# A change to a kernel

A Trainium2 kernel in Tile for eight cores. Each change is traced through the code before it is run; then its result is given, and at the end why.

## The inputs

From the reference program:

~~~python
kernel_name = 'mk_seq_postln_d1_jaxref_r4_f91004'
_drawn_inputs = setup_float32
def setup_float32(seed: int=0):
    np.random.seed(seed)
    _w = jnp.asarray
    def _L0_attn_setup():
        import jax, jax.numpy as jnp
        import numpy as np
        B_SZ, L, D, N, R = (2, 512, 512, 128, 128)
        key = jax.random.key(0)
        ks = jax.random.split(key, 8)
        s = lambda k, shape: jax.random.normal(k, shape, jnp.float32) * 0.02
        return {'x': jax.random.normal(ks[0], (B_SZ, L, D), jnp.float32), 'norm_w': jnp.ones((D,), jnp.float32), 'select_proj_w': s(ks[1], (D, D)), 'select_proj_b': jnp.zeros((D,), jnp.float32), 'select_gate': jnp.ones((D,), jnp.float32), 'x_proj_w': s(ks[2], (R + 2 * N, D)), 'dt_proj_w': s(ks[3], (D, R)), 'dt_proj_b': jnp.zeros((D,), jnp.float32), 'A_log': s(ks[4], (D, N)), 'D_param': jnp.ones((D,), jnp.float32), 'out_proj_w': s(ks[5], (D, D))}
    _L0_attn_in = _L0_attn_setup()
    def _L0_ffn_setup():
        import jax, jax.numpy as jnp
        import numpy as np
        DIM_IN = 512
        DIM_HIDDEN = 2048
        key = jax.random.key(0)
        k_x, k_g, k_u, k_d = jax.random.split(key, 4)
        s_in = 1.0 / np.sqrt(DIM_IN)
        s_hid = 1.0 / np.sqrt(DIM_HIDDEN)
        x = jax.random.normal(k_x, (4, 512, DIM_IN), dtype=jnp.float32)
        w_gate = jax.random.uniform(k_g, (DIM_HIDDEN, DIM_IN), jnp.float32, -s_in, s_in)
        w_up = jax.random.uniform(k_u, (DIM_HIDDEN, DIM_IN), jnp.float32, -s_in, s_in)
        w_down = jax.random.uniform(k_d, (DIM_IN, DIM_HIDDEN), jnp.float32, -s_hid, s_hid)
        return {'x': x, 'w_gate': w_gate, 'w_up': w_up, 'w_down': w_down}
    _L0_ffn_in = _L0_ffn_setup()
    _d = {'L0_attn_x': _L0_attn_in['x'], 'L0_attn_norm_w': _L0_attn_in['norm_w'], 'L0_attn_select_proj_w': _L0_attn_in['select_proj_w'], 'L0_attn_select_proj_b': _L0_attn_in['select_proj_b'], 'L0_attn_select_gate': _L0_attn_in['select_gate'], 'L0_attn_x_proj_w': _L0_attn_in['x_proj_w'], 'L0_attn_dt_proj_w': _L0_attn_in['dt_proj_w'], 'L0_attn_dt_proj_b': _L0_attn_in['dt_proj_b'], 'L0_attn_A_log': _L0_attn_in['A_log'], 'L0_attn_D_param': _L0_attn_in['D_param'], 'L0_attn_out_proj_w': _L0_attn_in['out_proj_w'], 'L0_ffn_w_gate': _L0_ffn_in['w_gate'], 'L0_ffn_w_up': _L0_ffn_in['w_up'], 'L0_ffn_w_down': _L0_ffn_in['w_down']}
    _x0 = _d['L0_attn_x']
    _d['L0_attn_x'] = jax.random.normal(jax.random.fold_in(jax.random.key(0), 1), (2, 1024, 512), dtype=_x0.dtype)
    del _x0
    return _d
def setup_float32(seed=0):
    import zlib
    import numpy as np
    out = dict(_drawn_inputs(seed))
    spreads = {'L0_attn_norm_w': (1.0, 0.2),
     'L0_attn_select_proj_b': (0.0, 0.8),
     'L0_attn_select_gate': (1.0, 0.6),
     'L0_attn_dt_proj_b': (0.0, 0.8),
     'L0_attn_D_param': (1.0, 0.2)}
    factors = {'L0_attn_dt_proj_w': 8.0, 'L0_attn_A_log': 38.692}
    for name, (base, spread) in spreads.items():
        noise = np.random.default_rng([zlib.crc32(name.encode()), seed]).standard_normal(out[name].shape)
        drawn = base * np.exp(spread * noise) if base else spread * noise
        out[name] = jnp.asarray(drawn.astype(out[name].dtype))
    for name, factor in factors.items():
        out[name] = (out[name] * factor).astype(out[name].dtype)
    return out
def setup_inputs():
    return {k: jnp.asarray(v).astype(jnp.bfloat16) for k, v in setup_float32(0).items()}
~~~

## The kernel

This version passes the check below.

~~~python
import concourse.bass as bass
from concourse import mybir
from concourse.kernels.custom_comms.mesh import tile_mesh_allgather_device, tile_mesh_alltoall_device
AF = mybir.ActivationFunctionType
ALU = mybir.AluOpType
F32 = mybir.dt.float32
BF = mybir.dt.bfloat16
PSUM = bass.MemoryType.PSUM
DRAM = bass.MemoryType.DRAM
L = 1024
NCH = 16
GROUP = [list(range(8))]
def input_shard_spec():
    q = ("core_b", "hbm")
    return {
        "L0_attn_dt_proj_w": (q, None),
        "L0_attn_dt_proj_b": (q,),
        "L0_attn_A_log": (q, None),
        "L0_attn_D_param": (q,),
    }
def kernel(tc, ins, outs):
    nc = tc.nc
    out = outs[0]
    M, A = ALU.mult, ALU.add
    x = ins["L0_attn_x"]
    pid = nc.partition_id()
    b = pid // 4
    q = pid % 4
    sg = dict(skip_group_check=True)
    from contextlib import ExitStack
    with ExitStack() as es:
        E = es.enter_context
        P1 = E(tc.tile_pool(name="persist", bufs=1))
        chp = E(tc.tile_pool(name="chain", bufs=3, space=PSUM))
        exp_ = E(tc.tile_pool(name="ex", bufs=3, space=PSUM))
        ffp = E(tc.tile_pool(name="ff", bufs=1, space=PSUM))
        yp = E(tc.tile_pool(name="yp", bufs=1, space=PSUM))
        dp = E(tc.tile_pool(name="dscr", bufs=1, space=DRAM))
        def ch_tile(dt=F32):
            return chp.tile([128, 512], F32, name="ch", tag="ch") if dt == F32 else chp.tile([128, 1024], BF, name="chb", tag="ch")
        ident = P1.tile([128, 128], BF, name="ident")
        ones = P1.tile([128, 128], BF, name="ones")
        zer = P1.tile([128, 128], BF, name="zer")
        AM = P1.tile([128, 32, 128], BF, name="AM")
        dtm = P1.tile([128, 2, L], BF, name="dtm")
        dt2 = P1.tile([128, 4, 2, 32], BF, name="dt2")
        Cb = P1.tile([128, L], BF, name="Cb")
        ybase = P1.tile([128, L], BF, name="ybase")
        wgT = P1.tile([128, 4, 2048], BF, name="wgT")
        wuT = P1.tile([128, 4, 2048], BF, name="wuT")
        wdT = P1.tile([128, 16, 512], BF, name="wdT")
        woT = P1.tile([128, 4, 512], BF, name="woT")
        BT = P1.tile([128, 2, 8, 128], BF, name="BT")
        uT = P1.tile([128, 8, 128], BF, name="uT")
        eps6 = P1.tile([128, 1], F32, name="eps6")
        mhalf = P1.tile([64, 1], F32, name="mhalf")
        uD = [dp.tile([128, 32, 128], BF, name=f"uD{i}") for i in range(3)]
        ap_ = E(tc.tile_pool(name="ap", bufs=4))
        pap = E(tc.tile_pool(name="pap", bufs=2))
        winp = E(tc.tile_pool(name="win", bufs=2))
        wp = E(tc.tile_pool(name="wp", bufs=5))
        vmp = E(tc.tile_pool(name="vmp", bufs=2))
        hp = E(tc.tile_pool(name="hp", bufs=3))
        a_t, pa_t, U_t, ysb_t = {}, {}, {}, {}
        def load_u(tb):
            v = uD[tb % 3][0:32, :, :]
            for ul in range(4):
                r0 = 64 * (ul % 2) + 32 * (ul // 2)
                v = uD[tb % 3][r0:r0 + 32, :, :]
                nc.sync.dma_start(out=bass.AP(v.tensor, v.offset, [[32 * 128 + 128, 32], [1, 128]]), in_=uT[32 * ul:32 * ul + 32, tb, :])
            U = winp.tile([128, 32, 128], BF, name="U", tag="U")
            nc.sync.dma_start(out=U[:], in_=uD[tb % 3][:, :, :])
            U_t[tb] = U
        def e_bank(kind, c, h, rg, early=False):
            hr = slice(64 * h, 64 * h + 64)
            ex = ch_tile() if early else exp_.tile([128, 512], F32, name="ex", tag="ex")
            if kind == "a":
                R = 4
                rhs = dtm[hr, :, c * 64:(c + 1) * 64]
                dst = a_t[c][:]
            else:
                R = 8
                rhs = dt2[hr, c]
                dst = pa_t[c][:]
            exv = ex[:].rearrange("p (r s t) -> p r s t", r=R, s=2)
            dv = dst[:, :, 64 * h:64 * h + 64].rearrange("p t (s r) -> p r s t", s=2)[:, R * rg:R * rg + R]
            mm = [lambda r=r: nc.tensor.matmul(exv[:, r], AM[hr, R * rg + r, :], rhs, start=True, stop=True, **sg) for r in range(R)]
            return mm, lambda: nc.scalar.activation(dv, exv, AF.Exp)
        esched = {}
        for c in range(NCH):
            for rg in range(8):
                esched.setdefault(max(8 * c - 9 + rg, -1), []).append([("a", c, h, rg) for h in range(2)])
        for cc in range(4):
            for k in range(8):
                esched.setdefault(max(k - 2, -1) if cc == 0 else 32 * cc - 22 + 4 * k, []).append([("p", cc, k % 2, k // 2)])
        def e_step(s):
            for n, banks in enumerate(esched.get(s, ())):
                if s < 0:
                    yield
                for kind, c, h, rg in banks:
                    if kind == "a" and c not in a_t:
                        a_t[c] = ap_.tile([128, 64, 128], BF, name="a", tag="a")
                    if kind == "p" and c not in pa_t:
                        pa_t[c] = pap.tile([128, 32, 128], BF, name="pa", tag="pa")
                bs = [e_bank(*bk, early=s < 0 and n % 2 == 1) for bk in banks]
                for r in range(len(bs[0][0])):
                    for mm, _ in bs:
                        mm[r]()
                for _, ac in bs:
                    ac()
        es.enter_context(tc.manual_schedule(engines={mybir.EngineType.PE, mybir.EngineType.DVE, mybir.EngineType.Activation, mybir.EngineType.Pool, mybir.EngineType.SP}))
        pre_pool = tc.tile_pool(name="pre", bufs=1)
        pre = pre_pool.__enter__()
        xTo = pre.tile([128, L], BF, name="xTo")
        wsn = wdT[:, 8:12, :]
        wxn = wdT[:, 12:15, :]
        wdn = pre.tile([128, 128], BF, name="wdn")
        wsT = woT
        wxT = pre.tile([128, 4, 384], BF, name="wxT")
        wdtT = pre.tile([128, 128], BF, name="wdtT")
        wgf = wgT[:].rearrange("p k d -> p (k d)")
        xnt = wgf[:, 0:4096].rearrange("p (t d) -> p t d", t=8)
        xtk = wgf[:, 4096:8192].rearrange("p (t d) -> p t d", t=8)
        xnr = wuT[:, :, 0:L]
        xm = wuT[:, :, L:2 * L]
        zt = wdT[:, 0:8, :]
        HS = [slice(0, 512), slice(512, 1024)]
        nw = pre.tile([128, 4], BF, name="nw")
        sb = pre.tile([128, 4], BF, name="sb")
        sgt = pre.tile([128, 4], BF, name="sgt")
        nwo = pre.tile([128, 1], BF, name="nwo")
        dpb = pre.tile([128, 1], BF, name="dpb")
        Dp = pre.tile([128, 1], BF, name="Dp")
        al = pre.tile([128, 128], BF, name="al")
        nc.sync.dma_start(out=xtk[:, 0:4, :], in_=x[bass.ds(b, 1), 0:512, :].rearrange("o (t p) d -> p (o t) d", p=128))
        nc.scalar.dma_start(out=wsn, in_=ins["L0_attn_select_proj_w"].rearrange("(m p) d -> p m d", p=128))
        nc.sync.dma_start(out=xtk[:, 4:8, :], in_=x[bass.ds(b, 1), 512:1024, :].rearrange("o (t p) d -> p (o t) d", p=128))
        nc.scalar.dma_start(out=al[:], in_=ins["L0_attn_A_log"][:, :])
        nc.scalar.dma_start(out=wdn[:], in_=ins["L0_attn_dt_proj_w"][:, :])
        nc.sync.dma_start(out=wxn, in_=ins["L0_attn_x_proj_w"].rearrange("(m p) d -> p m d", p=128))
        nc.sync.dma_start_transpose(out=xTo[:], in_=x[bass.ds(b, 1), :, bass.ds(q * 128, 128)].rearrange("o t d -> (o t) d"))
        with nc.allow_non_contiguous_dma(reason="small vectors"):
            nc.gpsimd.dma_start(out=nw[:], in_=ins["L0_attn_norm_w"].rearrange("(k p) -> p k", p=128))
            nc.gpsimd.dma_start(out=sgt[:], in_=ins["L0_attn_select_gate"].rearrange("(k p) -> p k", p=128))
            nc.gpsimd.dma_start(out=sb[:], in_=ins["L0_attn_select_proj_b"].rearrange("(k p) -> p k", p=128))
        nc.scalar.preload_act_table_set("natural_log_exp_and_others")
        nc.vector.memset(ones[:], 1.0)
        nc.vector.memset(zer[:], 0.0)
        nc.vector.memset(eps6[:], 1e-6)
        nc.vector.memset(mhalf[:], -0.5)
        nc.gpsimd.memset(ident[:], 0.0)
        nc.gpsimd.affine_select(out=ident[:], in_=ident[:], compare_op=ALU.not_equal, fill=1.0, base=0, pattern=[[-1, 128]], channel_multiplier=1)
        with nc.allow_non_contiguous_dma(reason="small vectors"):
            nc.gpsimd.dma_start(out=dpb[:], in_=ins["L0_attn_dt_proj_b"].rearrange("(p o) -> p o", o=1))
            nc.gpsimd.dma_start(out=nwo[:], in_=ins["L0_attn_norm_w"][bass.ds(q * 128, 128)].rearrange("(p o) -> p o", o=1))
            nc.gpsimd.dma_start(out=Dp[:], in_=ins["L0_attn_D_param"].rearrange("(p o) -> p o", o=1))
        nc.gpsimd.memset(zt.rearrange("p a b -> p (a b)"), 0.0)
        for i in range(3):
            nc.sync.dma_start(out=uD[i][:, :, :].rearrange("p s d -> p (s d)"), in_=zt.rearrange("p a b -> p (a b)"))
        nc.gpsimd.memset(dtm[:], 0.0)
        nc.gpsimd.memset(dt2[:], 0.0)
        nc.gpsimd.memset(BT[:], 0.0)
        nwf = pre.tile([128, 4], F32, name="nwf")
        gtf = pre.tile([128, 4], F32, name="gtf")
        gb = pre.tile([128, 4], F32, name="gb")
        dpbf = pre.tile([128, 1], F32, name="dpbf")
        nwof = pre.tile([128, 1], F32, name="nwof")
        Df = pre.tile([128, 1], F32, name="Df")
        mask = pre.tile([128, 32], F32, name="mask")
        maskb = pre.tile([128, 32], BF, name="maskb")
        ss = pre.tile([128, 8], F32, name="ss")
        lns = pre.tile([128, 8], F32, name="lns")
        rst = pre.tile([128, 8], F32, name="rst")
        wu = exp_.tile([128, 512], F32, name="wu", tag="ex")
        nc.vector.memset(AM[:, 0:4, :].rearrange("p r n -> p (r n)"), 0.0)
        def filler(n):
            for _ in range(n):
                nc.tensor.matmul(wu[:], ones[:], AM[:, 0:4, :].rearrange("p r n -> p (r n)"), start=True, stop=True, **sg)
        ffuse = [False]
        def transpose_block(dst, srcs, on_act=False, scale=None):
            tp = ffp.tile([128, 1024], BF, name="tpf", tag="ff") if len(srcs) == 4 and ffuse[0] else ch_tile(BF)
            n = len(srcs) * 128
            for i, sr in enumerate(srcs):
                nc.tensor.transpose(tp[:, i * 128:(i + 1) * 128], sr, ident[:])
            if on_act:
                nc.scalar.activation(dst, tp[:, 0:n], AF.Copy)
            elif scale is None:
                nc.vector.tensor_copy(dst, tp[:, 0:n])
            else:
                nc.vector.tensor_scalar(dst, tp[:, 0:n], scale, None, M)
        filler(9)
        for t in range(8):
            junk = pre.tile([128, 512], BF, name="junk", tag="junk", bufs=2)
            if t % 2 == 0:
                nc.scalar.activation(junk[:], xtk[:, t, :], AF.Square, accum_out=ss[:, t:t + 1])
            else:
                nc.vector.scalar_tensor_tensor(junk[:], xtk[:, t, :], 1.0, xtk[:, t, :], M, M, accum_out=ss[:, t:t + 1])
            if t % 4 == 3:
                g = slice(t - 3, t + 1)
                nc.scalar.activation(lns[:, g], ss[:, g], AF.Ln, bias=eps6[:], scale=1.0 / 512)
                nc.scalar.activation(rst[:, g], lns[:, g], AF.Exp, scale=-0.5)
            if t == 3:
                nc.vector.tensor_copy(nwf[:], nw[:])
                for k in range(4):
                    transpose_block(wsT[:, k, :], [wsn[:, m, k * 128:(k + 1) * 128] for m in range(4)], scale=nwf[:, k:k + 1])
                filler(3)
                for tt in range(4):
                    nc.vector.tensor_scalar(xnt[:, tt, :], xtk[:, tt, :], rst[:, tt:tt + 1], None, M)
        an = pre.tile([128, 128], BF, name="an")
        nc.scalar.activation(an[:], al[:], AF.Exp)
        nc.vector.tensor_copy(gtf[:], sgt[:])
        nc.vector.tensor_tensor(gb[:], gtf[:], sb[:], M)
        def xn_transposes(h):
            for k in range(4):
                transpose_block(xnr[:, k, HS[h]], [xnt[:, t, k * 128:(k + 1) * 128] for t in range(4 * h, 4 * h + 4)], on_act=(h == 0 and k % 2 == 1))
        def select(h):
            for m in range(4):
                ps = ch_tile()
                for k in range(4):
                    nc.tensor.matmul(ps[:], wsT[:, k, m * 128:(m + 1) * 128], xnr[:, k, HS[h]], start=(k == 0), stop=(k == 3))
                nc.scalar.activation(xm[:, m, HS[h]], ps[:], AF.Sigmoid, bias=gb[:, m:m + 1], scale=gtf[:, m:m + 1])
                nc.vector.tensor_tensor(xm[:, m, HS[h]], xm[:, m, HS[h]], xnr[:, m, HS[h]], M)
        xn_transposes(0)
        for t in range(4, 8):
            nc.vector.tensor_scalar(xnt[:, t, :], xtk[:, t, :], rst[:, t:t + 1], None, M)
        select(0)
        xn_transposes(1)
        nc.vector.tensor_reduce(mask[:], ident[:].rearrange("p (k r) -> p r k", k=4), axis=mybir.AxisListType.X, op=A)
        nc.vector.tensor_scalar(maskb[:], mask[:], -1.0, None, M)
        for g in range(4):
            nc.gpsimd.tensor_tensor(AM[:, 8 * g:8 * g + 8, :], an[:].unsqueeze(1).broadcast_to([128, 8, 128]), maskb[:, 8 * g:8 * g + 8].unsqueeze(2).broadcast_to([128, 8, 128]), M)
        for dst, src in ((dpbf, dpb), (nwof, nwo), (Df, Dp)):
            nc.vector.tensor_copy(dst[:], src[:])
        select(1)
        for k in range(4):
            transpose_block(wxT[:, k, :], [wxn[:, m, k * 128:(k + 1) * 128] for m in range(3)], scale=nwf[:, k:k + 1])
        transpose_block(wdtT[:], [wdn[:]])
        Bb = pre.tile([128, L], BF, name="Bb")
        dtf = pre.tile([128, L], BF, name="dtf")
        uu = pre.tile([128, L], BF, name="uu")
        cbp = pre.tile([128, L], BF, name="cbp")
        def proj(j, h):
            ps = ch_tile()
            for k in range(4):
                nc.tensor.matmul(ps[:], wxT[:, k, j * 128:(j + 1) * 128], xm[:, k, HS[h]], start=(k == 0), stop=(k == 3))
            return ps
        drs = []
        for h in range(2):
            ps = proj(0, h)
            dr = pre.tile([128, 512], BF, name="dr", tag="dr", bufs=2)
            nc.vector.tensor_copy(dr[:], ps[:])
            drs.append(dr)
        nc.scalar.activation(Bb[:, HS[0]], proj(1, 0)[:], AF.Copy)
        for h in range(2):
            ps = ch_tile()
            nc.tensor.matmul(ps[:], wdtT[:], drs[h][:], start=True, stop=True)
            nc.scalar.activation(dtf[:, HS[h]], ps[:], AF.Softplus, bias=dpbf[:])
        def mk_dtm(h):
            for qd in range(4):
                rs_ = slice(32 * qd, 32 * qd + 32)
                nc.vector.tensor_copy(dtm[rs_, qd % 2, HS[h]], dtf[rs_, HS[h]])
        def mk_u(h):
            nc.vector.scalar_tensor_tensor(uu[:, HS[h]], xm[:, bass.ds(q, 1), HS[h]].rearrange("p o t -> p (o t)"), nwof[:], dtf[:, HS[h]], M, M)
        def mk_uT(h):
            transpose_block(uT[:, 4 * h:4 * h + 4, :].rearrange("p a d -> p (a d)"), [uu[:, h * 512 + k * 128:h * 512 + (k + 1) * 128] for k in range(4)])
        def mk_BT(h):
            tp = ffp.tile([128, 1024], BF, name="tpf", tag="ff") if h else ch_tile(BF)
            for k in range(4):
                nc.tensor.transpose(tp[:, k * 128:(k + 1) * 128], Bb[:, h * 512 + k * 128:h * 512 + (k + 1) * 128], ident[:])
            for ul in range(4):
                r0 = 64 * (ul % 2) + 32 * (ul // 2)
                nc.vector.tensor_copy(BT[r0:r0 + 32, ul // 2, 4 * h:4 * h + 4, :].rearrange("p a d -> p (a d)"), tp[32 * ul:32 * ul + 32, 0:512])
        def mk_dt2(h):
            s1 = pre.tile([128, 64, 4], F32, name="s1", tag="f32", bufs=2)
            s2 = pre.tile([128, 64, 2], F32, name="s2", tag="s2")
            s3 = pre.tile([128, 64], F32, name="s3", tag="s3")
            dv = dtf[:, HS[h]].rearrange("p (j i) -> p j i", i=8)
            nc.vector.tensor_tensor(s1[:], dv[:, :, 0:4], dv[:, :, 4:8], A)
            nc.vector.tensor_tensor(s2[:], s1[:, :, 0:2], s1[:, :, 2:4], A)
            nc.vector.tensor_tensor(s3[:], s2[:, :, 0], s2[:, :, 1], A)
            for qd in range(4):
                rs_ = slice(32 * qd, 32 * qd + 32)
                nc.vector.tensor_copy(dt2[rs_, 2 * h:2 * h + 2, qd % 2, :], s3[rs_, :].rearrange("p (c j) -> p c j", c=2))
        def mk_ybase(h):
            hs = HS[h]
            nc.vector.tensor_tensor(cbp[:, hs], Cb[:, hs], Bb[:, hs], M)
            cbu = pre.tile([128, 512], F32, name="cbu", tag="f32", bufs=2)
            ps = exp_.tile([128, 512], F32, name="cb", tag="ex")
            nc.tensor.matmul(ps[:], ones[:], cbp[:, hs], start=True, stop=True)
            nc.vector.tensor_tensor(cbu[:], ps[:], uu[:, hs], M)
            nc.vector.memset(cbu[:].rearrange("p (j i) -> p j i", i=8)[:, :, 7], 0.0)
            nc.vector.scalar_tensor_tensor(ybase[:, hs], xTo[:, hs], Df[:], cbu[:], M, A)
        epre = e_step(-1)
        def e_some(n):
            for _ in range(n):
                next(epre, None)
        mk_dtm(0)
        mk_u(0)
        e_some(2)
        mk_uT(0)
        load_u(0)
        load_u(1)
        e_some(1)
        mk_BT(0)
        mk_dt2(0)
        e_some(2)
        nc.vector.tensor_copy(Cb[:, HS[0]], proj(2, 0)[:])
        e_some(99)
        def pre_rest():
            ffuse[0] = True
            mk_ybase(0)
            yield
            mk_dtm(1)
            yield
            mk_u(1)
            yield
            ps = exp_.tile([128, 512], F32, name="pb", tag="ex")
            for k in range(4):
                nc.tensor.matmul(ps[:], wxT[:, k, 128:256], xm[:, k, HS[1]], start=(k == 0), stop=(k == 3))
            nc.scalar.activation(Bb[:, HS[1]], ps[:], AF.Copy)
            yield
            ps = exp_.tile([128, 512], F32, name="pc", tag="ex")
            for k in range(4):
                nc.tensor.matmul(ps[:], wxT[:, k, 256:384], xm[:, k, HS[1]], start=(k == 0), stop=(k == 3))
            nc.scalar.activation(Cb[:, HS[1]], ps[:], AF.Copy)
            yield
            mk_uT(1)
            yield
            mk_dt2(1)
            yield
            mk_BT(1)
            yield
            mk_ybase(1)
            yield
        ffn_loads = []
        for k in range(4):
            ffn_loads.append((woT[:, k, :], ins["L0_attn_out_proj_w"][:, k * 128:(k + 1) * 128]))
        for k in range(4):
            ffn_loads.append((wgT[:, k, :], ins["L0_ffn_w_gate"][:, k * 128:(k + 1) * 128]))
            ffn_loads.append((wuT[:, k, :], ins["L0_ffn_w_up"][:, k * 128:(k + 1) * 128]))
        for k in range(16):
            ffn_loads.append((wdT[:, k, :], ins["L0_ffn_w_down"][:, k * 128:(k + 1) * 128]))
        ybank = yp.tile([128, 512], F32, name="ybank")
        nc.tensor.matmul(ybank[:], zer[:], Cb[:, 0:512], start=True, stop=True, **sg)
        NU = 32
        ubank, bbt, vt, Hs, mcur = {}, {}, {}, {}, {}
        ylist = {}
        step = [0]
        def y_add(delay, *e):
            ylist.setdefault(step[0] + delay, []).append(e)
        def bu(u, i):
            bk = chp.tile([128, 512], F32, name="ch", tag="ch")
            hr = slice(64 * (u % 2), 64 * (u % 2) + 64)
            Uv = U_t[u // 4][hr].rearrange("p (j i) d -> p i j d", i=8)[:, i]
            nc.tensor.matmul(bk[:].rearrange("p (j d) -> p j d", j=4), BT[hr, (u % 4) // 2, u // 4, :], Uv, start=True, stop=True, **sg)
            return bk
        def ymm(u, jj, i, src):
            t = u * 32 + jj * 8 + i
            col = t % 512
            nc.tensor.matmul(ybank[:, col:col + 1], src, Cb[:, t:t + 1], start=False, stop=True, **sg)
        def a_of(u, i):
            return a_t[u // 2][:].rearrange("p (j i) d -> p j i d", i=8)[:, 4 * (u % 2):4 * (u % 2) + 4, i, :]
        def chain_op(u, i, nb):
            w = wp.tile([128, 4, 128], BF, name="w", tag="w")
            nc.vector.tensor_tensor(w[:], (ubank[u][:] if i == 1 else ubank[u][:].rearrange("p (j d) -> p j d", j=4)), a_of(u, i), M)
            nc.tensor.matmul(nb[:], ident[:], w[:].rearrange("p j d -> p (j d)"), start=False, stop=True, **sg)
            ubank[u] = nb
            if i < 7:
                for jj in range(4):
                    y_add(1, u, jj, i, w[:, jj, :])
            else:
                bb = hp.tile([128, 4, 128], BF, name="bb", tag="bb", bufs=2)
                nc.scalar.activation(bb[:].rearrange("p j d -> p (j d)"), nb[:], AF.Copy)
                bbt[u] = bb
        def h_tile(u):
            if u not in Hs:
                Hs[u] = hp.tile([128, 4, 128], BF, name="H", tag="H")
            return Hs[u]
        def h_v(u, jj):
            if u == 0 and jj == 0:
                nc.vector.memset(h_tile(0)[:, 0, :], 0.0)
            v = vmp.tile([128, 128], BF, name="v", tag="v")
            nc.vector.tensor_tensor(v[:], h_tile(u)[:, jj, :], pa_t[u // 8][:, (u % 8) * 4 + jj, :], M)
            vt["v"] = v
        def h_add(u, jj):
            dst = h_tile(u)[:, jj + 1, :] if jj < 3 else h_tile(u + 1)[:, 0, :]
            nc.vector.tensor_tensor(dst, vt["v"][:], bbt[u][:, jj, :], A)
            y_add(1, u, jj, 7, dst)
        def m_op(u, i):
            mt = mmp.tile([128, 4, 128], BF, name="m", tag="m")
            prev = Hs[u][:] if i == 0 else mcur[u][:]
            eng = nc.vector if i == 0 or (i == 1 and u % 4 == 3) else nc.gpsimd
            eng.tensor_tensor(mt[:], a_of(u, i), prev, M)
            mcur[u] = mt
            for jj in range(4):
                y_add(3, u, jj, i, mt[:, jj, :])
        def evac(cc):
            ysb_t[cc] = ysp.tile([128, 256], BF, name="ysb", tag="ysb")
            col = (cc % 2) * 256
            nc.vector.tensor_tensor(ysb_t[cc][:], ybank[:, col:col + 256], ybase[:, cc * 256:(cc + 1) * 256], A)
            if cc < 2:
                nc.vector.memset(ybank[:, col:col + 256], 0.0)
        def layernorm(dst, src):
            st = fp.tile([64, 6], F32, name="st", tag="st", bufs=2)
            mv = fp.tile([64, 2], F32, name="mv", tag="mv", bufs=2)
            rs = fp.tile([64, 1], F32, name="rs", tag="rs", bufs=2)
            nc.vector.bn_stats(st[:], src)
            nc.vector.bn_aggr(mv[:], st[:])
            nc.vector.tensor_scalar(rs[:], mv[:, 1:2], 1e-5, None, A)
            yield
            nc.gpsimd.tensor_tensor(rs[:], rs[:], mhalf[:], ALU.pow)
            yield
            yield
            nc.vector.tensor_scalar(dst, src, mv[:, 0:1], rs[:], ALU.subtract, M)
        def post(cc):
            xtok = fp.tile([64, 512], BF, name="xtok", tag="xtok", bufs=1)
            for bb in range(2):
                nc.sync.dma_start(out=xtok[32 * bb:32 * bb + 32, :], in_=x[bb].rearrange("(c r t) d -> c r t d", r=8, t=32)[cc][bass.ds(pid, 1)].rearrange("o t d -> (o t) d"))
            rc = ysp.tile([128, 8, 32], BF, name="rc", tag="rc")
            tile_mesh_alltoall_device(tc, rc[:], ysb_t[cc][:].rearrange("p (s t) -> p s t", s=8), replica_groups=GROUP)
            for _ in range(7):
                yield
            rc2 = fp.tile([128, 4, 2, 32], BF, name="rc2", tag="rc2", bufs=1)
            nc.vector.tensor_copy(rc2[:], rc[:].rearrange("p (b k) t -> p k b t", b=2))
            yield
            po = ffp.tile([64, 512], F32, name="po", tag="ff")
            for k in range(4):
                lt = rc2[:, k].rearrange("p b t -> p (b t)")
                nc.tensor.matmul(po[:], lt, woT[:, k, :], start=(k == 0), stop=(k == 3))
            yield
            r = fp.tile([64, 512], F32, name="r", tag="r", bufs=1)
            nc.vector.tensor_tensor(r[:], po[:], xtok[:], A)
            h1 = fp.tile([64, 512], BF, name="h1", tag="h1", bufs=1)
            yield from layernorm(h1[:], r[:])
            yield
            tp = ffp.tile([128, 4, 256], BF, name="tp", tag="ff")
            for k in range(4):
                nc.tensor.transpose(tp[:, k, 0:64], h1[:, k * 128:(k + 1) * 128], ident[0:64, 0:64])
            yield
            hT = fp.tile([128, 4, 64], BF, name="hT", tag="hT", bufs=1)
            nc.vector.tensor_copy(hT[:], tp[:, :, 0:64])
            yield
            gT = fp.tile([128, 16, 64], BF, name="gT", tag="gT", bufs=1)
            gu = ffp.tile([128, 2, 2, 2, 64], F32, name="gu", tag="ff")
            def silu(pc):
                g = gu[:, pc % 2]
                t2 = fp.tile([128, 2, 64], BF, name="t2", tag="t2", bufs=2)
                nc.vector.scalar_tensor_tensor(t2[:], t1s[pc][:], 1.0, g[:, 0], A, M)
                nc.vector.scalar_tensor_tensor(gT[:, pc * 2:pc * 2 + 2, :], t2[:], 0.5, g[:, 1], M, M)
            t1s = {}
            for pc in range(8):
                for w, wt in enumerate((wgT, wuT)):
                    for ht in range(2):
                        hh = pc * 2 + ht
                        for k in range(4):
                            nc.tensor.matmul(gu[:, pc % 2, w, ht, :], wt[:, k, hh * 128:(hh + 1) * 128], hT[:, k, :], start=(k == 0), stop=(k == 3), **sg)
                t1s[pc] = fp.tile([128, 2, 64], F32, name="t1", tag="t1", bufs=2)
                nc.scalar.activation(t1s[pc][:], gu[:, pc % 2, 0], AF.Tanh, scale=0.5)
                if pc:
                    silu(pc - 1)
                yield
            silu(7)
            yield
            pd = ffp.tile([128, 4, 64], F32, name="pd", tag="ff")
            for k in range(4):
                for hh in range(16):
                    nc.tensor.matmul(pd[:, k, :], wdT[:, hh, k * 128:(k + 1) * 128], gT[:, hh, :], start=(hh == 0), stop=(hh == 15), **sg)
                    if hh % 8 == 7:
                        yield
            dT = fp.tile([128, 4, 64], BF, name="dT", tag="hT", bufs=1)
            nc.scalar.activation(dT[:], pd[:], AF.Copy)
            yield
            pt = ffp.tile([64, 1024], BF, name="pt", tag="ff")
            for k in range(4):
                nc.tensor.transpose(pt[:, k * 128:(k + 1) * 128], dT[:, k, :], ident[:])
            yield
            r2 = fp.tile([64, 512], F32, name="r2", tag="r", bufs=1)
            nc.vector.tensor_tensor(r2[:], pt[:, 0:512], h1[:], A)
            ot = fp.tile([64, 512], BF, name="ot", tag="ot", bufs=1)
            yield from layernorm(ot[:], r2[:])
            yield
            ev = dp.tile([64, 8, 512], BF, name=f"ev{cc}") if cc < 3 else ap_.tile([64, 8, 512], BF, name="evs", tag="a")
            tile_mesh_allgather_device(tc, ev[:], ot[:], "R p f -> S p R f", replica_groups=GROUP)
            for bb in range(2):
                nc.sync.dma_start(out=out[bb, cc * 256:(cc + 1) * 256, :].rearrange("(r t) d -> t r d", r=8), in_=ev[32 * bb:32 * bb + 32, :, :])
            yield
        posts = []
        def post_slice():
            for g in list(posts):
                try:
                    next(g)
                except StopIteration:
                    posts.remove(g)
        rest = pre_rest()
        for s in range(4 * (NU + 3)):
            step[0] = s
            if s == 11:
                for _ in rest:
                    pass
                pre_pool.__exit__(None, None, None)
                mmp = E(tc.tile_pool(name="mmp", bufs=10))
                ysp = E(tc.tile_pool(name="ysp", bufs=2))
                fp = E(tc.tile_pool(name="fp", bufs=1))
            ph = s % 4
            u0, uh, um = s // 4, s // 4 - 2, s // 4 - 3
            if ph == 1 and u0 % 4 == 1 and 1 <= u0 // 4 < 7:
                load_u(u0 // 4 + 1)
            if 12 <= s < 12 + len(ffn_loads):
                nc.sync.dma_start_transpose(out=ffn_loads[s - 12][0], in_=ffn_loads[s - 12][1])
            act = [(u, i) for u, i in ((u0 - 1, ph + 4), (u0, ph)) if 0 <= u < NU]
            for _ in e_step(s):
                pass
            nbs = {}
            for u, i in act:
                nbs[u] = bu(u, i)
                if i == 0:
                    b0 = hp.tile([128, 4, 128], BF, name="b0", tag="b0", bufs=1)
                    nc.scalar.activation(b0[:].rearrange("p j d -> p (j d)"), nbs[u][:], AF.Copy)
                    ubank[u] = b0
            yl = ylist.pop(s, [])
            half = len(yl) // 2
            ops = [(u, i) for u, i in act if i > 0]
            parts = [yl[:half], yl[half:]]
            for k in range(2):
                if k < len(ops):
                    chain_op(*ops[k], nbs[ops[k][0]])
                for yy in parts[k]:
                    ymm(*yy)
                if k == 0 and 0 <= uh < NU:
                    h_v(uh, ph)
            if 0 <= uh < NU:
                h_add(uh, ph)
            if 0 <= um < NU:
                for i in ((0, 1, 2), (3,), (4, 5), (6,))[ph]:
                    m_op(um, i)
            if um >= 8 and um % 8 == 0 and ph == 3:
                cc = um // 8 - 1
                evac(cc)
                posts.append(post(cc))
            post_slice()
            if s < 11:
                next(rest, None)
        for k in sorted(ylist):
            for yy in ylist[k]:
                ymm(*yy)
        evac(3)
        posts.append(post(3))
        while posts:
            post_slice()
~~~

## The check

Each version is built for the chip and then run in the instruction-level simulator with its race detector on. The run must end, and the outputs must be finite and agree with the reference within bounds. A version can fail by a data race, a semaphore race, a deadlock, NaN or inf, wrong values, a read of memory that it has not written, or a refusal by the build. The simulator fills memory that was never written with NaN and refuses most reads of bytes that still belong to an earlier tile. Tile gives a tile its slot at its first write; tiles of one tag take their slots in the order in which the code first writes them, while other ready work may be reordered; a deadlock over slots is found when the kernel is built.

## Change 1, to the kernel above

~~~diff
--- before.py
+++ after.py
@@ -389,7 +389,7 @@
         def m_op(u, i):
             mt = mmp.tile([128, 4, 128], BF, name="m", tag="m")
             prev = Hs[u][:] if i == 0 else mcur[u][:]
-            eng = nc.vector if i == 0 or (i == 1 and u % 4 == 3) else nc.gpsimd
+            eng = nc.vector if i == 0 or (i == 1 and u % 2 == 1) else nc.gpsimd
             eng.tensor_tensor(mt[:], a_of(u, i), prev, M)
             mcur[u] = mt
             for jj in range(4):
@@ -441,26 +441,22 @@
             nc.vector.tensor_copy(hT[:], tp[:, :, 0:64])
             yield
             gT = fp.tile([128, 16, 64], BF, name="gT", tag="gT", bufs=1)
-            gu = ffp.tile([128, 2, 2, 2, 64], F32, name="gu", tag="ff")
-            def silu(pc):
-                g = gu[:, pc % 2]
-                t2 = fp.tile([128, 2, 64], BF, name="t2", tag="t2", bufs=2)
-                nc.vector.scalar_tensor_tensor(t2[:], t1s[pc][:], 1.0, g[:, 0], A, M)
-                nc.vector.scalar_tensor_tensor(gT[:, pc * 2:pc * 2 + 2, :], t2[:], 0.5, g[:, 1], M, M)
-            t1s = {}
-            for pc in range(8):
+            for pc in range(4):
+                gu = ffp.tile([128, 2, 4, 64], F32, name="gu", tag="ff")
                 for w, wt in enumerate((wgT, wuT)):
-                    for ht in range(2):
-                        hh = pc * 2 + ht
+                    for ht in range(4):
+                        hh = pc * 4 + ht
                         for k in range(4):
-                            nc.tensor.matmul(gu[:, pc % 2, w, ht, :], wt[:, k, hh * 128:(hh + 1) * 128], hT[:, k, :], start=(k == 0), stop=(k == 3), **sg)
-                t1s[pc] = fp.tile([128, 2, 64], F32, name="t1", tag="t1", bufs=2)
-                nc.scalar.activation(t1s[pc][:], gu[:, pc % 2, 0], AF.Tanh, scale=0.5)
-                if pc:
-                    silu(pc - 1)
+                            nc.tensor.matmul(gu[:, w, ht, :], wt[:, k, hh * 128:(hh + 1) * 128], hT[:, k, :], start=(k == 0), stop=(k == 3), **sg)
+                    if w == 0:
+                        yield
+                t1 = fp.tile([128, 4, 64], F32, name="t1", tag="t1", bufs=1)
+                nc.scalar.activation(t1[:], gu[:, 0], AF.Tanh, scale=0.5)
                 yield
-            silu(7)
-            yield
+                t2 = fp.tile([128, 4, 64], BF, name="t2", tag="t2", bufs=1)
+                nc.vector.scalar_tensor_tensor(t2[:], t1[:], 1.0, gu[:, 0], A, M)
+                nc.vector.scalar_tensor_tensor(gT[:, pc * 4:pc * 4 + 4, :], t2[:], 0.5, gu[:, 1], M, M)
+                yield
             pd = ffp.tile([128, 4, 64], F32, name="pd", tag="ff")
             for k in range(4):
                 for hh in range(16):
~~~

### Trace

1. Hunks in order.
 - `m_op`: the engine for `i == 1` becomes `nc.vector` for every odd `u` rather than for `u % 4 == 3`. It touches tag `m` (mmp, bufs 10) and `a_t`.
 - `gu`: one `[128,2,2,2,64]` PSUM tile per post becomes four `[128,2,4,64]` tiles, tag `ff` (bufs 1). Loop trips drop from 8 to 4 and `ht` runs 0..3.
 - Yields: each trip now has three (after `w == 0`, after the tanh, after the gT write).
 - `t1`, `t2`: four columns of 64, bufs 1 each. The `silu` helper and its one-trip delay go away.

2. `m_op`. For u=1, i=1, `nc.vector.tensor_tensor(mt[:], a_of(u, i), prev, M)` has both inputs and the output in SBUF, bf16, all starting at partition 0. `prev` is `mcur[1]`, written by the i=0 op on the same vector engine. The Trainium skill's VectorE page says the drain does not make a same-engine read-after-write safe without a semaphore. Tile tracks that dependence and generates the wait. The i=2 op on GpSimd then reads a DVE-written tile, also tracked. Operands legal; closed.

3. Size of `gu`. 2·4·64 = 512 fp32 = 2048 bytes, one bank, the same as before. Does a `start=True` damage a neighbour group? Groups run k=0..3 to completion before the next `start`, and the PSUM page says that `first_mm` clears bits and not data. The `yield` after `w == 0` falls between complete groups. `gu[:, 0]` keeps its sums while `gu[:, 1]` is filled. Closed.

4. Indices. `hh = pc*4 + ht` covers 0..15: pc=0 gives 0..3, pc=2 gives 8..11, pc=3 gives 12..15. gT is written at `pc*4:pc*4+4`, so all 16 rows are written before pd reads `gT[:, hh, :]`. The formula is unchanged: (tanh(g/2)+1)·g·0.5·up. The second `scalar_tensor_tensor` has one PSUM input (`gu[:, 1]`), and the first likewise (`gu[:, 0]`), so the limit of one PSUM tensor input per instruction holds. Values closed.

5. The `ff` slot within one post. The second `gu` is first written after the first's last reader, the gT write, in program order. `pd` comes after pc=3's gT write. No cycle inside one post. Likewise `t1` and `t2` at bufs 1: the next write follows the last read in code order. SBUF: t1 was 2·512 bytes and is now 1024; t2 was 2·256 and is now 512. No growth.

6. The number of yields has changed, and posts are interleaved by `post_slice`, so overlap between successive posts needs counting. Segment n is what the n-th `next` runs, in the new code:
 - 1: xtok, all-to-all; 2–7 empty; 8: rc2; 9: po.
 - 10: r and bn; 11: pow; 12: empty; 13: h1 written.
 - 14: tp; 15: hT.
 - 16, 17, 18: pc 0; 19–21: pc 1; 22–24: pc 2; 25–27: pc 3.
 - 28–35: pd (4·2 yields); 36: dT; 37: pt.
 - 38: r2 and bn; 39: pow; 40: empty; 41: `nc.vector.tensor_scalar(dst, src, mv[:, 0:1], rs[:], ...)` reading r2 into ot.
 - 42: allgather and output; 43: end.
 
 The old code had 8 gu segments (16–23), silu(7) in 24, pd in 25–32, dT 33, pt 34, r2 35, the last read of r2 in 38, allgather in 39. So everything from pd on is three segments later.

7. Posts 0 and 1. Evac at `um % 8 == 0 and ph == 3`, `um = s//4 - 3`: um=8 gives s=47, um=16 gives s=79, um=24 gives s=111. The offset is 32 segments. Post 1's segment 9 (po, tag ff) meets post 0's segment 41; pt was last read in 38. Post 1's segment 10 (r, tag `r`, bufs 1) meets segment 42; r2 was last read in 41. Clear by one segment. Posts 1 and 2 have the same offset. Closed.

8. Posts 2 and 3. The loop is `range(4 * (NU + 3))` = 0..139. Post 2 starts at s=111, so the loop runs its segments 1..29 (139−111+1). Then `evac(3)`, `posts.append(post(3))`, and the `while posts` loop: the first `post_slice` runs post 2's segment 30 and post 3's segment 1. The offset is now 29, not 32.
 - ff: post 3's segment 9 writes po in the round of post 2's segment 38, and post 2 is earlier in the list, so r2's read of pt precedes po in code order. Clear.
 - hT tag: post 3's segment 15 against 44; dT last read in 37. Clear.
 - h1: post 3's segment 13 against 42; last read 38. Clear.
 - gT: post 3's segment 18, long after pd. Clear.
 - `r`: post 3's segment 10 runs in the round of post 2's segment 39. Is r2 finished? Its last read is in post 2's segment 41, two rounds later.

9. Following that one. `r = fp.tile([64, 512], F32, name="r", tag="r", bufs=1)` and `r2 = fp.tile([64, 512], F32, name="r2", tag="r", bufs=1)` share one slot. In code order the DVE stream is: post 2's r2 add and bn_stats (38), then post 3's `nc.vector.tensor_tensor(r[:], po[:], xtok[:], A)` (10), then post 2's `tensor_scalar` on `r2` (41). Tile's release of r2 depends on all its accessors, so the r write must wait for the segment-41 read.

10. Could the scheduler move that read ahead? `tc.manual_schedule(engines={... DVE ...})` names DVE, so its instructions keep the written order. The r write, earlier on the DVE queue, waits for a slot that only a later instruction on the same queue can free. That is a cycle, found when the kernel is built, not a stale read, since the write never gets the slot.

11. Check against the passing version's count: there the last r2 read is segment 38, in the round of post 3's segment 9, one round before r's first write. It fits by exactly one round, and three extra yields overrun it by two, consistent with the code before the change passing.

12. Remaining: st, mv, rs have bufs 2. Post 3's first set goes to the slot of post 2's first layernorm, finished by segment 13, so no additional cycle there. ot: post 3's write comes far after post 2's allgather.

13. Weighing: arithmetic, operands, banks and m_op's engine all close. The one fault is the slot of tag `r` between post 2 and post 3, certain on every schedule because the order is fixed by the code. Forecast: a deadlock over slots, at build.

Verdict before the run: it deadlocks (chance of passing: 4 in 100).

### Result

The version deadlocked.

~~~text
concourse.bass_interp.DeadlockException: Deadlock detected!
Tile r_7332 (needed by I-7333, InstTensorTensor from kernel.py::432) is waiting for a slot of tag 'r' (without tag= or offset=, a tile's tag is its name) of pool 'fp' (bufs=1); all of that tag's slots are held by r2_7317.
If the tiles on a line above must be live at the same time, raise bufs= for their tag or give some of them another tag.
Core 0, ins I-7338, InstBNStats from kernel.py::407 deadlocked waiting for instruction I-7333, InstTensorTensor from kernel.py::432 to complete in instruction I-7338
Core 0, ins I-7339, InstBNStatsAggregate from kernel.py::408 deadlocked waiting for instruction I-7338, InstBNStats from kernel.py::407 to complete in instruction I-7339
Core 0, ins I-7340, InstTensorScalarPtr from kernel.py::409 deadlocked waiting for instruction I-7339, InstBNStatsAggregate from kernel.py::408 to complete in instruction I-7340
Core 0, ins I-7341, InstTensorTensor from kernel.py::411 deadlocked waiting for instruction I-7340, InstTensorScalarPtr from kernel.py::409 to complete in instruction I-7341
Core 0, ins I-7342, InstTensorScalarPtr from kernel.py::414 deadlocked waiting for instruction I-7340, InstTensorScalarPtr from kernel.py::409 to start in instruction I-7342
Core 0, ins I-7345, InstRemoteDMABroadcastHostgenTriggerAnt from custom_comms/mesh.py::135 deadlocked waiting for instruction I-7341, InstTensorTensor from kernel.py::411 to start in instruction I-7345
Core 0, ins I-7346, InstRegisterAlu from custom_comms/mesh.py::135 deadlocked waiting for instruction I-7345, InstRemoteDMABroadcastHostgenTriggerAnt from custom_comms/mesh.py::135 to start in instruction I-7346
Core 0, ins I-7348, InstRemoteDMABroadcastHostgenTriggerAnt from custom_comms/mesh.py::144 deadlocked waiting for instruction I-7342, InstTensorScalarPtr from kernel.py::414 to complete in instruction I-7348
[cut]
~~~

## Trying a fix

Steps 8 to 10 found it. `r_7332`, needed by I-7333 (post 3's `r` add, `kernel.py::432`), waits for the one slot of tag `r` held by `r2_7317`, whose segment-41 read follows on the vector queue. The repair must shorten a post: dropping the added `yield` after `w == 0` restores order without more buffers.

~~~diff
--- before.py
+++ after.py
@@ -449,6 +449,4 @@
                         for k in range(4):
                             nc.tensor.matmul(gu[:, w, ht, :], wt[:, k, hh * 128:(hh + 1) * 128], hT[:, k, :], start=(k == 0), stop=(k == 3), **sg)
-                    if w == 0:
-                        yield
                 t1 = fp.tile([128, 4, 64], F32, name="t1", tag="t1", bufs=1)
                 nc.scalar.activation(t1[:], gu[:, 0], AF.Tanh, scale=0.5)
~~~

Four trips of two yields fill segments 16 to 23, so pd takes 24 to 31, dT 32, pt 33, and r2's last read falls in 37. Post 3 writes r in the round of post 2's segment 39, two rounds later. The tanh now follows both halves of gu in one segment, which needs no new order, and no space is added. A second fault hidden by the deadlock remains possible, but the `ff`, `h1` and `t1` orders close. Chance of passing: 94 in 100.

The patched version passed the check.

The run confirms that the kernel builds without the deadlock and that outputs, with the wider `gu` trips and the new `m_op` rule together, stay within bounds; it was not run on a chip. The patch cures the fault: the last read of `r2` now stands before post 3's write of `r` in code order. A shorter post was not the only possible repair, as the attempt's "must" has it: the message also names a larger `bufs=` or another tag. The patch gives up the change's pause between the gate and up matmuls, so both halves and the tanh fall in one segment. Neither hunk was tested alone.

## Why change 1 failed

The deciding rule comes from the code and the message: a tile's slot is released after its last access. When that access stands later on the same in-order queue than the write that waits for the slot, neither can run.

Before the change the same shared slot was safe by one round: the last read of `r2` fell in segment 38, and post 3 wrote `r` in the round of post 2's segment 39.

On a chip. The build stops while the instructions are being ordered, so no program exists and nothing reaches a chip.

The trace in hindsight. The forecast was right. Steps 8 to 10 decided it, and they hold on a recount with the numbers that they take from steps 6 and 7: segments 1 to 43, starts at s=47, 79 and 111, and 29 segments run by s=139. Step 11's margin also holds, one round to spare before and two rounds short after.

Step 10 inferred from the name `tc.manual_schedule` that DVE keeps the written order. No printed line defines that, but I-7342 waiting for I-7340 "to start" agrees with it.

The patched version keeps the change's `m_op` line and its `gu` code but for one yield, so its pass bears out steps 2 to 4 in the simulator, and step 5's slot order with them. It showed no second fault behind the deadlock.

To carry over. When a change adds, removes or moves yields in a generator whose instances are interleaved, recount the last access of each tile against the write by a later instance that needs its slot, for every tag that the instances share and with its number of slots, using the smallest offset between instances, here the one after the main loop ends.
